# A change to a kernel

A Trainium2 kernel in raw Bass. Each change is traced through the code before it is run; then its result is given, and at the end why.

## The inputs

From the reference program:

~~~python
kernel_name = 'mk_macaron_d1_jaxref_r4_16e6c2'
_drawn_inputs = setup_inputs
def setup_inputs(seed: int=0):
    np.random.seed(seed)
    _w = jnp.asarray
    def _L0_attn_setup():
        import jax, jax.numpy as jnp
        import numpy as np
        B, T, C = (4, 1024, 256)
        H = 16
        LS = 64
        EPS = 1e-06
        def rmsnorm(x, w):
            xf = x.astype(jnp.float32)
            y = xf * jax.lax.rsqrt(jnp.mean(xf * xf, axis=-1, keepdims=True) + EPS)
            return y.astype(x.dtype) * w
        key = jax.random.key(seed)
        k1, k2, k3 = jax.random.split(key, 3)
        x = jax.random.normal(k1, (B, T, C), dtype=jnp.float32)
        w_qkv = jax.random.normal(k2, (C, 3 * C), dtype=jnp.float32) * (1.0 / np.sqrt(C))
        ln_w = jnp.ones((C,), dtype=jnp.float32)
        w_proj = jax.random.normal(k3, (C, C), dtype=jnp.float32) * (1.0 / np.sqrt(C))
        return {'x': x, 'w_qkv': w_qkv, 'ln_w': ln_w, 'w_proj': w_proj}
    _L0_attn_in = _L0_attn_setup()
    def _L0_ffn_setup():
        import jax, jax.numpy as jnp
        import numpy as np
        B, S, H = (4, 512, 256)
        E, K = (8, 2)
        I_R, I_S = (4 * H, 8 * H)
        CAP_FACTOR = 1.25
        SCALE = 1.0
        key = jax.random.key(seed)
        ks = jax.random.split(key, 9)
        std = 0.02
        return {'x': jax.random.normal(ks[0], (B, S, H), jnp.float32), 'router_w': std * jax.random.normal(ks[1], (E, H), jnp.float32), 'rg': std * jax.random.normal(ks[2], (E, H, I_R), jnp.float32), 'ru': std * jax.random.normal(ks[3], (E, H, I_R), jnp.float32), 'rd': std * jax.random.normal(ks[4], (E, I_R, H), jnp.float32), 'sg': std * jax.random.normal(ks[5], (H, I_S), jnp.float32), 'su': std * jax.random.normal(ks[6], (H, I_S), jnp.float32), 'sd': std * jax.random.normal(ks[7], (I_S, H), jnp.float32)}
    _L0_ffn_in = _L0_ffn_setup()
    _d = {'L0_attn_x': _L0_attn_in['x'], 'L0_attn_w_qkv': _L0_attn_in['w_qkv'], 'L0_attn_ln_w': _L0_attn_in['ln_w'], 'L0_attn_w_proj': _L0_attn_in['w_proj'], 'L0_ffn_router_w': _L0_ffn_in['router_w'], 'L0_ffn_rg': _L0_ffn_in['rg'], 'L0_ffn_ru': _L0_ffn_in['ru'], 'L0_ffn_rd': _L0_ffn_in['rd'], 'L0_ffn_sg': _L0_ffn_in['sg'], 'L0_ffn_su': _L0_ffn_in['su'], 'L0_ffn_sd': _L0_ffn_in['sd']}
    _x0 = _d['L0_attn_x']
    _d['L0_attn_x'] = jax.random.normal(jax.random.fold_in(jax.random.key(seed), 1), (2, 2048, 256), dtype=_x0.dtype)
    del _x0
    return _d
def setup_inputs(seed=0):
    import zlib
    import numpy as np
    out = dict(_drawn_inputs(seed))
    spreads = {'L0_attn_ln_w': (1.0, 0.2)}
    factors = {'L0_ffn_router_w': 3.758, 'L0_ffn_rg': 3.293, 'L0_ffn_ru': 3.254, 'L0_ffn_rd': 3.248}
    for name, (base, spread) in spreads.items():
        noise = np.random.default_rng([zlib.crc32(name.encode()), seed]).standard_normal(out[name].shape)
        drawn = base * np.exp(spread * noise) if base else spread * noise
        out[name] = jnp.asarray(drawn.astype(out[name].dtype))
    for name, factor in factors.items():
        out[name] = (out[name] * factor).astype(out[name].dtype)
    return out
~~~

## The kernel

This version passes the check below. Parts that the changes do not touch are left out, as marked.

~~~python
import math
from contextlib import ExitStack
import concourse.bass as bass
from concourse import mybir
F32 = mybir.dt.float32
F32R = mybir.dt.float32r
I32 = mybir.dt.int32
ALU = mybir.AluOpType
ACT = mybir.ActivationFunctionType
AX = mybir.AxisListType.X
P = 128
LN_EPS = 1e-5
# ... lines 13 to 15 left out
GROUP = 64
HD = 16
def wait(eng, semaphore, value):
    if value > 0:
        eng.wait_ge(semaphore, value)
def program(nc, x_in, w_qkv, ln_w, w_proj, router_w, rg, ru, rd, sg, su, sd, out):
    B, S, C = x_in.shape
    T = B * S
    E = router_w.shape[0]
    I = rg.shape[2]
# ... lines 26 to 28 left out
    KC = C // P
    NCH = I // P
    NT = T // P
    BT = 512 // P
    NB = T // 512
    SB = 512
    EBLOCK = (3 * P, CAP - 3 * P)
    ETILES = (EBLOCK[0] // P, EBLOCK[1] // P)
    MAXT = max(ETILES)
    NEB = 2 * E
    NH = C // HD
    assert C == 256 and KC == 2 and I == 1024 and SU == 2 and NCH == 8 and EBLOCK == (384, 256) and NB == 8
    PIECE = 2 * KC * P + C
    HALF_PIECE = PIECE // 2
    ROW = C + 1 + E
# ... lines 44 to 50 stand in the diff
    with ExitStack() as ctx:
        def dram(name, shape, dt):
            return nc.dram_tensor(name, shape, dt, kind="Internal").ap()
        def sb(name, shape, dt, on=ctx):
            return on.enter_context(nc.sbuf_tensor(name, shape, dt))
        def psum(name, shape):
            return ctx.enter_context(nc.psum_tensor(name, shape, F32))
        def sem(name):
# ... lines 59 to 64 stand in the diff
        x = sb("x", [P, NT, C], F32)
        start_mem = ExitStack()
        raw = sb("raw", [P, NCH, PIECE], F32, start_mem)
# ... lines 68 to 70 left out
        ident = sb("ident", [P, P], F32)
# ... lines 72 to 131 left out
        att = ExitStack()
        aw = sb("aw", [P, 2, KC, 4 * C], F32R, att)
        raw_att = ExitStack()
# ... lines 135 to 143 stand in the diff
        azh = sb("azh", [P, KC, P], F32R, att)
        azl = sb("azl", [P, KC, P], F32R, att)
        qk = sb("qk", [P, 2, C], F32, att)
        p_s = sb("p_s", [P, NH, GROUP], F32, att)
        smax = sb("smax", [P, NH], F32, att)
        ph = sb("ph", [P, NH // 2, P], F32R, att)
        pl = sb("pl", [P, NH // 2, P], F32R, att)
# ... lines 151 to 165 left out
        quad = psum("quad", [P, 2, 512])
        misc = psum("misc", [P, 2, 512])
        gate_p = [gate_up_p[:, 0, :], quad[:, 0, :]]
        up_p = [gate_up_p[:, 1, :], quad[:, 1, :]]
        names = """const x_l0 x_l1 gate_full silu_done up_full h_done hh_done down_done hl_done hl_fused h_last hh_last hl_last down_last added_last
            warm x_first ln_first ln_late first_rows first_t first_zh
            eo_done shared_added misc_full misc_free st_in0 st_in1 first_in0 first_in1 first_in2 first_in3 wh_done wh_half wl_done
# ... lines 173 to 181 stand in the diff
        FIRST_COUNT = [48, 48, 80, 80]
        FIRST_GROUP = [0, 1, 2, 2, 3, 3, 3, 3]
        FIRST_AT = {0: 2, 1: 4, 2: 6}
        first_bank = lambda h: misc[:, h, :].rearrange("p (k c) -> p k c", k=KC)
        first_half = lambda h: slice(h * SB // 2, (h + 1) * SB // 2)
# ... lines 187 to 190 left out
        scat = [sm["scat0"], sm["scat1"]]
        xr_in = [sm["xr_in0"], sm["xr_in1"]]
        sadd = [sm["sadd0"], sm["sadd1"]]
# ... lines 194 to 199 stand in the diff
            return FB * f + PH[phase] + b
        def chunk(f, phase, b, c):
            return NCH * blk(f, phase, b) + c
        BEHIND = 2
        LAST = chunk(1, "s1", NB - 1, NCH - 1)
        last_half = lambda h: slice(h * SB // 2, (h + 1) * SB // 2)
# ... lines 206 to 257 left out
        XB = NEB // 2
        SADD = (16 * ETILES[0], 16 * ETILES[1])
        FSTEPS = (NB + BEHIND) * NCH // 2
        LAG = {"stats": 4, "z": 5, "keys": 6, "probs": 7, "out": 8}
        assert NT + LAG["out"] == FSTEPS
        def fused_chunk(s):
            b, c = divmod(2 * s, NCH)
            return (0, "s1", b, c) if b < NB else (1, "s0", b - NB, c)
# ... lines 266 to 279 left out
        def tile_at(s, stage):
            t = s - LAG[stage]
            return t if 0 <= t < NT else None
# ... lines 283 to 286 left out
        def _(pe):
# ... lines 288 to 419 left out
            def z_transpose(t):
                pe.wait_ge(sm["a_zn"], t + 1)
                wait(pe, sm["a_qn"], t)
                wait(pe, sm["a_masked"], t - 1)
                for k in range(KC):
                    last = pe.transpose(quad[:, 0, k * P:(k + 1) * P], azn[:, k * P:(k + 1) * P], ident[:, :])
                last.then_inc(sm["a_t"], 1)
            def y_transpose(t):
                pe.wait_ge(sm["a_yn"], t + 1)
                for k in range(KC):
                    last = pe.transpose(quad[:, 1, k * P:(k + 1) * P], y_s[:, k * P:(k + 1) * P], ident[:, :])
                last.then_inc(sm["a_yt"], 1)
            def project(t):
                pe.wait_ge(sm["a_yl"], t + 1)
                split_product(quad[:, 1, C:2 * C], [(yh[:, k, :], yl[:, k, :], aw[:, 0, k, 3 * C:4 * C], aw[:, 1, k, 3 * C:4 * C])
                                                    for k in range(KC)], KC).then_inc(sm["a_x"], 1)
            def qkv(t, out):
                pe.wait_ge(sm["a_zl"], t + 1)
                wait(pe, sm["a_vl"], t)
                for dst, c0, c1, done in ((quad[:, 0, :], 0, 2 * C, "a_qk"), (quad[:, 1, 0:C], 2 * C, 3 * C, "a_v")):
                    if c0 and out is not None:
# ... lines 441 to 457 stand in the diff
                for j in range(NH // 2):
# ... lines 459 to 465 stand in the diff
                pe.wait_ge(sm["a_pl"], t + 1)
                pe.wait_ge(sm["a_vl"], t + 1)
                if keys is not None:
                    pe.wait_ge(sm["a_masked"], keys + 1)
                if out is not None:
                    pe.wait_ge(sm["a_o"], out + 1)
                q = t % VDEEP
                for j in range(NH // 2):
                    o = (j % 4) * P
                    pe.matmul(quad[:, j // 4, o:o + P], ph[:, j, :], vv[:, q, j, :, :].rearrange("p a c -> p (a c)"), start=True, stop=False)
                    last = pe.matmul(quad[:, j // 4, o:o + 64], pl[:, j, :], vv[:, q, j, 0, :], start=False, stop=True)
                last.then_inc(sm["a_y"], 1)
            def fused_step(s):
                f, phase, b, c = fused_chunk(s)
                z, keys, probs, out = (tile_at(s, stage) for stage in ("z", "keys", "probs", "out"))
                buf = buf_of(f, unit_of(phase, b))
                n = chunk(f, phase, b, c)
# ... lines 483 to 497 stand in the diff
                    z_transpose(z)
                if out is not None and not last_tiles:
                    y_transpose(out)
                loaded(f, phase, b, c)
                gate(n, b % 2, c, buf, SB)
                if out is not None and last_tiles:
                    y_transpose(out)
                if early_down:
# ... lines 506 to 514 stand in the diff
                    up(n, b % 2, c, buf, SB)
# ... lines 516 to 534 stand in the diff
                if any(block_at(pf, step, pb, c) is not None for step in ("T", "R", "M")):
                    wait(pe, sm["a_pl"], probs + 1 if probs is not None else upto(s, -LAG["probs"]))
                    prep(pf, pb, c)
                if c:
                    up(n + 1, b % 2, c + 1, buf, SB)
                if probs is not None:
                    values(probs, keys, out)
# ... lines 542 to 544 left out
                prep(pf, pb, c + 1)
            def fused():
# ... lines 547 to 552 stand in the diff
            def idle_products(n):
                for _ in range(n):
# ... lines 555 to 566 left out
            for landed, n in (("x_first", 2), ("ln_st", 2), ("ln_c", 1), ("ln_v", 3)):
                pe.wait_ge(sm[landed], 16 if landed == "x_first" else 1)
                idle_products(n)
            pe.wait_ge(sm["pool_const"], POOL_CONSTS)
# ... lines 571 to 588 left out
        def _(act):
# ... lines 590 to 640 left out
            def blocks(f, phase, todo):
                for b in todo:
                    ncol = EBLOCK[b % 2] if phase == "e" else SB
                    for c in range(NCH):
# ... lines 645 to 654 left out
                        if phase == "s0":
                            prep(f, b, c)
                        elif phase == "e":
                            if c in ROW_AT and b < NEB - 1:
# ... lines 659 to 674 stand in the diff
                for g in range(2):
                    for r in range(2):
                        src = quad[64 * g:64 * g + 64, 1, 0:C].rearrange("p (j r d) -> p j r d", r=2, d=HD)[:, :, r, :]
# ... lines 678 to 698 stand in the diff
                    nc.scalar.copy(yh[:, :, :], chunks(quad[:, 1, 0:C])).then_inc(sm["a_yh"], 1)
                if z is not None:
# ... lines 701 to 717 stand in the diff
                    values_high(z)
                if probs is not None:
# ... lines 720 to 728 stand in the diff
                    piece_high(1, 0, refill)
                h_high(n + 1, SB)
                if keys is not None:
                    act.wait_ge(sm["a_sub0"], keys + 1)
                    act.wait_ge(sm["a_sub1"], keys + 1)
                    nc.scalar.activation(p_s[:, :, :], p_s[:, :, :], ACT.Exp, scale=float(HD) ** -0.5).then_inc(sm["a_exp"], 1)
# ... lines 735 to 737 left out
            def fused():
                for s in range(FSTEPS):
                    if s == 2:
# ... lines 741 to 747 stand in the diff
            act.wait_ge(sm["r_in"], 16 * KC)
            nc.scalar.copy(router[:, :, 0, :], router_s[:, :, :]).then_inc(sm["rt_in"], 1)
            for h, done in ((0, "first_zh"), (1, "zh_done")):
                act.wait_ge(sm["misc_full" if h else "first_t"], 1)
                nc.scalar.copy(zh[:, 0, :, first_half(h)], first_bank(h)).then_inc(sm[done], 1)
# ... lines 753 to 760 left out
        def _(dve):
# ... lines 762 to 806 left out
                v.tensor_tensor(zl[:, b % 2, :, :], misc[:, :, :], zh[:, b % 2, :, :], ALU.subtract).then_inc(sm["misc_free"], 1)
# ... lines 808 to 822 left out
                v.tensor_reduce(lg[:, :, :], both, AX, ALU.add).then_inc(sm["misc_free"], 1)
# ... lines 824 to 917 left out
            def h_product(n, ncol):
                dve.wait_ge(sm["silu_done"], n + 1)
                dve.wait_ge(sm["up_full"], n + 1)
                if in_fused(n - 2):
                    wait_hl(dve, n - 2)
                v.tensor_tensor(h_s[:, n % 2, 0:ncol], up_p[bank_of(n)][:, 0:ncol], sg_s[:, n % 2, 0:ncol], ALU.mult).then_inc(sm["h_done"], 1)
# ... lines 924 to 1001 left out
            pairs = misc[:, :, :].rearrange("p b (j c) -> p (b j) c", c=P)
            def stats(t):
                m = t % 2
                dve.wait_ge(sm["shared_added"], shared_count(0, "s1", t // BT))
                v.bn_stats(ast[:, :], xtile(t)).then_inc(sm["av"], 1)
                dve.wait_ge(sm["av"], 3 * t + 1)
                v.bn_aggr(amv[:, m, :], ast[:, :]).then_inc(sm["av"], 1)
                dve.wait_ge(sm["av"], 3 * t + 2)
                v.tensor_scalar(ave[:, m:m + 1], amv[:, m, 1:2], LN_EPS, None, ALU.add).then_inc(sm["av"], 1)
            def normal(t):
                m = t % 2
                dve.wait_ge(sm["a_rs"], t + 1)
                wait(dve, sm["a_t"], t)
                v.tensor_scalar(azn[:, :], xtile(t), amv[:, m, 0:1], ard[:, m:m + 1], ALU.subtract, ALU.mult).then_inc(sm["a_zn"], 1)
            def values_low(t):
                dve.wait_ge(sm["a_vh"], t + 1)
                q = t % VDEEP
                for g in range(2):
                    for r in range(2):
                        src = quad[64 * g:64 * g + 64, 1, 0:C].rearrange("p (j r d) -> p j r d", r=2, d=HD)[:, :, r, :]
                        o = 32 * g + HD * r
                        rows = slice(64 * r, 64 * r + 64)
                        last = v.tensor_tensor(vv[rows, q, :, 1, o:o + HD], src, vv[rows, q, :, 0, o:o + HD], ALU.subtract)
# ... lines 1025 to 1035 stand in the diff
                v.tensor_tensor(p_s[:, :, :], quad[:, :, :].rearrange("p b (h c) -> p (b h) c", c=GROUP),
                                causal[:, :].unsqueeze(1).broadcast_to([P, NH, GROUP]), ALU.add).then_inc(sm["a_masked"], 1)
            def highest(t):
                dve.wait_ge(sm["a_masked"], t + 1)
                wait(dve, sm["a_sub0"], t)
                v.tensor_reduce(smax[:, :], p_s[:, :, :], AX, ALU.max).then_inc(sm["a_max"], 1)
            def subtracted(t):
                dve.wait_ge(sm["a_max"], t + 1)
                v.tensor_tensor(p_s[:, HALF:NH, :], p_s[:, HALF:NH, :],
                                smax[:, HALF:NH].unsqueeze(2).broadcast_to([P, NH - HALF, GROUP]), ALU.subtract).then_inc(sm["a_sub1"], 1)
            def outputs(t):
                dve.wait_ge(sm["a_y"], t + 1)
                wait(dve, sm["a_yt"], t)
                yp = quad[:, :, :].rearrange("p b (j a c) -> p (b j) c a", a=2, c=64)
                for g in range(2):
                    rows = slice(64 * g, 64 * g + 64)
                    last = v.tensor_reduce(y_s[rows, :].rearrange("p (j c) -> p j c", c=2 * HD), yp[rows, :, 32 * g:32 * g + 32, :], AX, ALU.add)
                last.then_inc(sm["a_ysum"], 1)
                dve.wait_ge(sm["a_rden"], t + 1)
                dve.wait_ge(sm["a_ysum"], t + 1)
                y_heads = y_s[:, :].rearrange("p (h d) -> p h d", d=HD)
                v.tensor_tensor(y_heads, y_heads, rden[:, :].unsqueeze(2).broadcast_to([P, NH, HD]), ALU.mult).then_inc(sm["a_yn"], 1)
# ... lines 1058 to 1064 left out
                v.tensor_reduce(den_a[:, :], p_s[:, :, :], AX, ALU.add).then_inc(sm["a_den"], 1)
# ... lines 1066 to 1072 left out
            def fused_step(s):
                f, phase, b, c = fused_chunk(s)
                z, keys, probs, out, ahead = (tile_at(s, stage) for stage in ("z", "keys", "probs", "out", "stats"))
                n = chunk(f, phase, b, c)
                draining = z is None and out is not None
                if out is not None:
                    dve.wait_ge(sm["a_yh"], out + 1)
                    v.tensor_tensor(yl[:, :, :], chunks(quad[:, 1, 0:C]), yh[:, :, :], ALU.subtract).then_inc(sm["a_yl"], 1)
                if ahead is not None and c:
                    stats(ahead)
                if z is not None:
                    dve.wait_ge(sm["a_zh"], z + 1)
                    v.tensor_tensor(azl[:, :, :], chunks(quad[:, 0, 0:C]), azh[:, :, :], ALU.subtract).then_inc(sm["a_zl"], 1)
# ... lines 1086 to 1098 left out
                if out is not None:
                    dve.wait_ge(sm["a_x"], out + 1)
                    v.tensor_tensor(xtile(out), quad[:, 1, C:2 * C], xtile(out), ALU.add).then_inc(sm["a_o"], 1)
                if probs is not None and c and not draining:
# ... lines 1103 to 1112 stand in the diff
                    h_product(n, SB)
                if ahead is not None and c == 0:
                    normal(ahead)
                if probs is not None:
                    inverse_sums(probs)
                if z is not None:
# ... lines 1119 to 1135 stand in the diff
                if draining:
                    others(s - 1, 1)
                if keys is not None:
# ... lines 1139 to 1149 left out
            def fused():
                for s in range(FSTEPS):
                    if s == 2:
                        dve.wait_ge(sm["aw_h"], 1)
                        v.tensor_tensor(aw[:, 1, :, :], aw_s[:, :, :], aw[:, 0, :, :], ALU.subtract).then_inc(sm["aw_l"], 1)
                    if s == LAG["z"]:
                        dve.wait_ge(sm["a_const"], 1)
                    fused_step(s)
                others(FSTEPS - 1, 0)
                others(FSTEPS - 1, 1)
# ... lines 1160 to 1219 left out
                v.scalar_tensor_tensor(out=xs, in0=out_p[:, h, :], scalar=0.5, in1=xs, op0=ALU.mult, op1=ALU.add).then_inc(sm["added_last"], 1)
        @block.gpsimd
        def _(pool):
# ... lines 1223 to 1236 left out
            for row in range(0, P, GROUP):
                own = causal[row:row + GROUP, :]
# ... lines 1239 to 1243 left out
            for dst, src, args in ((tok[:, :], itok[:, 0:NT], dict(pattern=[[P, NT]], base=0, channel_multiplier=1)),
                                   (prio[:, :, :], tile_expert(NT), dict(pattern=[[0, BT], [-1, E]], base=E, channel_multiplier=0)),
                                   (base[:, :, :], tile_expert(2 * NT), dict(pattern=[[0, BT], [CAP, E]], base=0, channel_multiplier=0))):
                then(g.iota(src, **args))
                then(g.tensor_copy(dst, src))
# ... lines 1249 to 1269 stand in the diff
                g.memset(vv[:, :, :, :, :].bitcast(F32), 0.0).then_inc(sm["a_const"], 1)
                pool.wait_ge(sm["a_const"], 1)
            def root(t):
                m = t % 2
                pool.wait_ge(sm["av"], 3 * t + 3)
                g.tensor_tensor(ard[:, m:m + 1], ave[:, m:m + 1], mhalf[:, 0:1], ALU.pow).then_inc(sm["a_rs"], 1)
            def piece_low(j):
                pool.wait_ge(sm["wh_done"], piece_of(1, 0, j) + 1)
                w = W[buf_of(1, 0)]
                g.tensor_tensor(w[:, 1, j, :], stage[:, j % 2, :], w[:, 0, j, :], ALU.subtract).then_inc(sm["wl_done"], 1)
            def fused_step(s):
                f, phase, b, c = fused_chunk(s)
                z, keys, ahead = (tile_at(s, stage) for stage in ("z", "keys", "stats"))
                n = chunk(f, phase, b, c)
                if ahead is not None:
                    root(ahead)
                if z is not None:
# ... lines 1287 to 1298 stand in the diff
                                    smax[:, 0:HALF].unsqueeze(2).broadcast_to([P, HALF, GROUP]), ALU.subtract).then_inc(sm["a_sub0"], 1)
                refill = c - 2 if phase == "s1" and b == NB - 1 else c + NCH - 2 if phase == "s0" and b == 0 else -1
# ... lines 1301 to 1376 left out
        def _(sp):
            def load_piece(f, u, j):
                p = piece_of(f, u, j)
                if p >= NCH + 2:
                    sp.wait_ge(sm["wl_done"], p - 1)
                if 1 <= u <= E:
                    e = u - 1
                    rows = lambda w: w[e].rearrange("(k p) i -> p k i", p=P)[:, :, j * P:(j + 1) * P]
                    gate, up, down = rows(rg), rows(ru), rd[e, j * P:(j + 1) * P, :]
                else:
                    i0 = (0 if u == 0 else NCH) + j
                    rows = lambda w: w.rearrange("(k p) i -> p k i", p=P)[:, :, i0 * P:(i0 + 1) * P]
                    gate, up, down = rows(sg), rows(su), sd[i0 * P:(i0 + 1) * P, :]
                st_ = stage[:, j % 2, :]
                sp.dma_start(st_[:, 0:KC * P].rearrange("p (k i) -> p k i", k=KC), gate).then_inc(st_in[j % 2], 16)
                sp.dma_start(st_[:, KC * P:2 * KC * P].rearrange("p (k i) -> p k i", k=KC), up).then_inc(st_in[j % 2], 16)
                sp.dma_start(st_[:, 2 * KC * P:PIECE], down).then_inc(st_in[j % 2], 16)
            def save_z(f, b):
                sp.wait_ge(sm["misc_free"], use[(f, "T", "s0", b)] + 1)
                cols = slice(b * SB, (b + 1) * SB)
                sp.dma_start(zh_d[:, :, cols], zh[:, b % 2, :, :].bitcast(F32)).then_inc(zsv[b % 2], 16)
                sp.dma_start(zl_d[:, :, cols], zl[:, b % 2, :, :].bitcast(F32)).then_inc(zsv[b % 2], 16)
            def load_z(f, phase, b):
                sp.wait_ge(sm["up_full"], NCH * (blk(f, phase, b) - 1))
                sp.wait_ge(zsv[b % 2], 32 * (NB // 2 * f + b // 2 + 1))
                cols = slice(b * SB, (b + 1) * SB)
                sp.dma_start(zh[:, b % 2, :, :].bitcast(F32), zh_d[:, :, cols]).then_inc(zin[b % 2], 16)
                sp.dma_start(zl[:, b % 2, :, :].bitcast(F32), zl_d[:, :, cols]).then_inc(zin[b % 2], 16)
            def load_rows(f, b):
                par, n = b % 2, ETILES[b % 2]
                if b >= 2:
                    sp.wait_ge(sm["misc_free"], use[(f, "T", "e", b - 2, KC - 1)] + 1)
# ... lines 1409 to 1411 left out
            def save_base(f, b):
                sp.wait_ge(sm["shared_added"], shared_count(f, "s0", b))
                sp.dma_start(y_rows[f][:, BT * b:BT * b + BT, :], x[:, BT * b:BT * b + BT, :]).then_inc(y_sv[b % 2], 16)
            def save_out(b):
                sp.wait_ge(sm["shared_added"], shared_count(1, "s1", b))
                sp.dma_start(out_rows[:, BT * b:BT * b + BT, :], x[:, BT * b:BT * b + BT, :]).then_inc(o_sv[b % 2], 16)
            def load_x(b):
                wait(sp, x_l[b % 2], 16 * (b // 2))
                sp.dma_start(x[:, BT * b:BT * b + BT, :], x_rows[:, BT * b:BT * b + BT, :]).then_inc(x_l[b % 2], 16)
            def load_sums(f, b):
                wait(sp, xs_in[b % 2], 16 * (NB // 2 * f + b // 2))
                sp.dma_start(x[:, BT * b:BT * b + BT, :], y_rows[f][:, BT * b:BT * b + BT, :]).then_inc(xs_in[b % 2], 16)
            INIT_TILES = E * CAP // P // NB
# ... lines 1425 to 1432 stand in the diff
                    if b < NB - 1:
                        save_z(f, b + 1)
                    if f == 0 and 4 + b < NB:
                        load_x(4 + b)
                    if b:
                        save_base(f, b - 1)
# ... lines 1439 to 1442 left out
            def expert_phase(f):
                for b in range(NEB):
                    if b + 2 < NEB:
                        load_rows(f, b + 2)
                    for jj in range(NCH // 2):
                        load_piece(f, 2 + b // 2, NCH // 2 * (b % 2) + jj)
                        if b == NEB - 1 and jj == 1:
                            load_z(f, "s1", 0)
                        if b == 0 and jj == 0:
                            save_base(f, NB - 1)
                    if f == 0 and b < NB:
# ... lines 1454 to 1464 stand in the diff
                    load_sums(f, b)
# ... lines 1466 to 1483 stand in the diff
                sp.dma_start(st_[:, 0:KC * P].rearrange("p (k i) -> p k i", k=KC), rows(sg)).then_inc(first_in[j], 16)
                sp.dma_start(st_[:, KC * P:2 * KC * P].rearrange("p (k i) -> p k i", k=KC), rows(su)).then_inc(first_in[j], 16)
                sp.dma_start(st_[:, 2 * KC * P:PIECE], sd[j * P:(j + 1) * P, :]).then_inc(first_in[j], 16)
            for h, landed in ((0, sm["x_first"]), (1, x_l[0])):
                sp.dma_start(x[:, 2 * h:2 * h + 2, :], x_rows[:, 2 * h:2 * h + 2, :]).then_inc(landed, 16)
# ... lines 1489 to 1492 left out
            def first_pieces(a, b, landed):
                for k in range(KC):
                    for o, w in ((0, sg), (KC * P, su)):
                        sp.dma_start(raw[:, a:b, o + k * P:o + (k + 1) * P],
                                     w[k * P:(k + 1) * P, a * P:b * P].rearrange("p (j i) -> p j i", i=P)).then_inc(landed, 16)
                sp.dma_start(raw[:, a:b, 2 * KC * P:PIECE],
                             sd[a * P:b * P, :].rearrange("(j p) c -> p j c", p=P)).then_inc(landed, 16)
# ... lines 1500 to 1505 left out
            sp.wait_ge(sm["pool_const"], POOL_CONSTS)
# ... lines 1507 to 1513 left out
            for f in range(2):
                if f == 0:
# ... lines 1516 to 1522 stand in the diff
        "L0_ffn_rd", "L0_ffn_sg", "L0_ffn_su", "L0_ffn_sd"]
_OUT = ((2, 2048, 256), "float32")
# ... lines 1525 to 1539 left out
~~~

## The check

Each version is built for the chip and then run in the instruction-level simulator with its race detector on. The run must end, and the outputs must be finite and agree with the reference within bounds. A version can fail by a data race, a semaphore race, a deadlock, NaN or inf, wrong values, a read of memory that it has not written, or a refusal by the build. The simulator fills memory that was never written with NaN and refuses most reads of bytes that still belong to an earlier tile.

## Change 1, to the kernel above

~~~diff
--- before.py
+++ after.py
@@ -44,7 +44,8 @@
     UNITS = SU + E
     FB = SU * NB + NEB
     VDEEP = 3
-    QKROWS = 64 + 3 * HD
+    PARTS = 4
+    HALF_HEADS = C // P * 4
     MAXSLOT = E * CAP - 1
     x_rows = x_in.rearrange("b s c -> (b s) c").rearrange("(t p) c -> p t c", p=P)
     out_rows = out.rearrange("b s c -> (b s) c").rearrange("(t p) c -> p t c", p=P)
@@ -59,6 +60,7 @@
             return ctx.enter_context(nc.semaphore(name))
         zh_d = dram("zh_d", [P, KC, T], F32)
         zl_d = dram("zl_d", [P, KC, T], F32)
+        heads_d = dram("heads_d", [2, 2, HALF_HEADS, PARTS, HD, C], F32)
         slots_d = [dram(f"slots{f}_d", [E * CAP, ROW], F32) for f in range(2)]
         y_d = [dram(f"y{f}_d", [T, C], F32) for f in range(2)]
         y_rows = [y.rearrange("(t p) c -> p t c", p=P) for y in y_d]
@@ -135,9 +137,9 @@
         aw_s = sb("aw_s", [P, KC, 4 * C], F32, raw_att)
         raw_att.close()
         k_t = sb("k_t", [P, NH // 2, 2, P], F32R, att)
-        q_t = sb("q_t", [P, NH // 2, 2, P], F32R, att)
-        qcat = sb("qcat", [P, NH, 64], F32, att)
-        kcat = sb("kcat", [P, NH, 64], F32, att)
+        q_t = sb("q_t", [P, NH // 2, 3, GROUP], F32R, att)
+        qkh = sb("qkh", [P, 2, C], F32R, att)
+        qkl = sb("qkl", [P, 2, C], F32R, att)
         lnw = sb("lnw", [P, C], F32, att)
         vv = sb("vv", [P, VDEEP, NH // 2, 2, 64], F32R, att)
         azn = sb("azn", [P, C], F32, att)
@@ -173,9 +175,9 @@
             ln_st ln_a ln_b ln_c ln_v ln_r ln_m ln_var ln_rstd ln_z zh_done zsv0 zsv1 zin0 zin1 r_in rt rt_in rt_mask rt_gap rt_exp
             rt_slot rt_rows scat0 scat1 xr_in0 xr_in1 meta_done
             sadd0 sadd1 y_sv0 y_sv1 xs_in0 xs_in1 o_sv0 o_sv1 init
-            aw_in aw_h aw_l av a_zn a_rs a_qke a_qr a_sub0 a_sub1 a_t a_zh a_zl a_qk a_v a_sq a_qn a_qc a_qlo a_qt a_qe a_s
-            a_exp a_pt a_ph a_pl a_vh a_vl a_y a_yn a_yt a_yh a_yl a_o a_x a_pad a_const a_ke0 a_ke1 a_kt
-            a_masked a_ysum a_max a_rden a_den pool_const""".split()
+            aw_in aw_h aw_l av a_zn a_rs a_qke a_qr a_sub0 a_sub1 a_t a_zh a_zl a_qk a_v a_sq a_qn a_s
+            a_exp a_pt a_ph a_pl a_vh a_vl a_y a_yn a_yt a_yh a_yl a_o a_x a_pad a_const a_qkt a_qkh a_qkl
+            qkh_sv0 qkh_sv1 qkl_sv0 qkl_sv1 q_in0 q_in1 k_in0 k_in1 a_masked a_ysum a_max a_rden a_den pool_const""".split()
         sm = {n: sem(n) for n in names}
         W = [w0, w1]
         first_in = [sm["first_in0"], sm["first_in1"], sm["first_in2"], sm["first_in3"]]
@@ -194,6 +196,10 @@
         y_sv = [sm["y_sv0"], sm["y_sv1"]]
         xs_in = [sm["xs_in0"], sm["xs_in1"]]
         o_sv = [sm["o_sv0"], sm["o_sv1"]]
+        qkh_sv = [sm["qkh_sv0"], sm["qkh_sv1"]]
+        qkl_sv = [sm["qkl_sv0"], sm["qkl_sv1"]]
+        q_in = [sm["q_in0"], sm["q_in1"]]
+        k_in = [sm["k_in0"], sm["k_in1"]]
         PH = {"s0": 0, "e": NB, "s1": NB + NEB}
         LEN = {"s0": NB, "e": NEB, "s1": NB}
         def blk(f, phase, b):
@@ -441,17 +447,25 @@
                         pe.wait_ge(sm["a_o"], out + 1)
                     split_product(dst, [(azh[:, k, :], azl[:, k, :], aw[:, 0, k, c0:c1], aw[:, 1, k, c0:c1])
                                         for k in range(KC)], KC).then_inc(sm[done], 1)
-            def pair_transposes(src, rows, done):
+            def head_transposes(t):
+                pe.wait_ge(sm["a_qn"], t + 1)
+                for j in range(2):
+                    for k in range(KC):
+                        o = j * C + k * P
+                        last = pe.transpose(quad[:, 0, o:o + P], qk[:, j, k * P:(k + 1) * P], ident[:, :])
+                last.then_inc(sm["a_qkt"], 1)
+            def prob_transposes(t):
+                pe.wait_ge(sm["a_exp"], t + 1)
+                wait(pe, sm["a_pl"], t)
                 for j in range(NH // 2):
-                    last = pe.transpose(misc[0:rows, j // 4, (j % 4) * P:(j % 4 + 1) * P],
-                                        src[:, 2 * j:2 * j + 2, :].rearrange("p h d -> p (h d)")[:, 0:rows], ident[:, :])
-                last.then_inc(sm[done], 1)
+                    last = pe.transpose(misc[:, j // 4, (j % 4) * P:(j % 4 + 1) * P],
+                                        p_s[:, 2 * j:2 * j + 2, :].rearrange("p h d -> p (h d)"), ident[:, :])
+                last.then_inc(sm["a_pt"], 1)
             def scores(t, z, out):
-                pe.wait_ge(sm["a_qe"], t + 1)
-                pe.wait_ge(sm["a_ke0"], t + 1)
-                pe.wait_ge(sm["a_ke1"], t + 1)
+                pe.wait_ge(q_in[t % 2], 32 * (t // 2 + 1))
+                pe.wait_ge(k_in[t % 2], 32 * (t // 2 + 1))
                 if z is not None:
-                    pe.wait_ge(sm["a_qn"], z + 1)
+                    pe.wait_ge(sm["a_qkl"], z + 1)
                     pe.wait_ge(sm["a_vl"], z + 1)
                 if out is not None:
                     pe.wait_ge(sm["a_o"], out + 1)
@@ -459,7 +473,8 @@
                     o = (j % 4) * P
                     for g, rows in ((1, P), (0, GROUP + 2)):
                         own = slice(GROUP * g, GROUP * g + GROUP)
-                        last = pe.matmul(quad[0:rows, j // 4, o:o + P].rearrange("p (r c) -> p r c", r=2), q_t[:, j, g, 0:rows],
+                        last = pe.matmul(quad[0:rows, j // 4, o:o + P].rearrange("p (r c) -> p r c", r=2),
+                                         q_t[:, j, g:g + 2, :].rearrange("p a c -> p (a c)")[:, 0:rows],
                                          k_t[:, j, :, own], start=(g == 1), stop=True, skip_group_check=(g == 0))
                 last.then_inc(sm["a_s"], 1)
             def values(t, keys, out):
@@ -483,15 +498,9 @@
                 pf, pb = prep_block(f, phase, b)
                 uses = [u for (uf, *key), u in use.items() if uf == 1 and key[0] in "TRM" and key[1] != "e"
                         and (STEPS_OF[1][key[-1]]["M" if key[0] == "M" else key[0]] < (pb, c))]
-                if uses:
-                    pe.wait_ge(sm["misc_free"], max(uses) + 1)
                 if c == 0:
                     ready(f, phase, b)
                 last_tiles, early_down = z is None, z is None or out is None or c == 0
-                if keys is not None:
-                    pe.wait_ge(sm["a_qlo"], keys + 1)
-                    wait(pe, sm["a_pl"], keys - 1)
-                    pair_transposes(qcat, QKROWS, "a_qt")
                 if z is not None:
                     if out is not None:
                         pe.wait_ge(sm["a_ysum"], out + 1)
@@ -506,9 +515,6 @@
                     down_of(*chunk_before(f, phase, b, c))
                 if out is not None:
                     project(out)
-                if keys is not None:
-                    pe.wait_ge(sm["a_qe"], keys + 1)
-                    pair_transposes(kcat, QKROWS, "a_kt")
                 if z is not None:
                     qkv(z, out)
                 if early_down:
@@ -516,19 +522,16 @@
                 else:
                     down_of(*chunk_before(f, phase, b, c))
                 if probs is not None:
-                    pe.wait_ge(sm["a_exp"], probs + 1)
-                    wait(pe, sm["a_pl"], probs)
-                    if keys is not None:
-                        pe.wait_ge(sm["a_ke0"], keys + 1)
-                        pe.wait_ge(sm["a_ke1"], keys + 1)
-                    pair_transposes(p_s, P, "a_pt")
+                    if uses:
+                        pe.wait_ge(sm["misc_free"], max(uses) + 1)
+                    prob_transposes(probs)
                 if not early_down:
                     up(n, b % 2, c, buf, SB)
-                if keys is not None and c and out is not None:
-                    scores(keys, z, out)
+                if z is not None:
+                    head_transposes(z)
                 loaded(f, phase, b, c + 1)
                 gate(n + 1, b % 2, c + 1, buf, SB)
-                if keys is not None and (c == 0 or out is None):
+                if keys is not None:
                     scores(keys, z, out)
                 if c == 0:
                     up(n + 1, b % 2, c + 1, buf, SB)
@@ -547,6 +550,7 @@
                 for s in range(FSTEPS):
                     if s == LAG["z"]:
                         pe.wait_ge(sm["aw_l"], 1)
+                        pe.wait_ge(sm["a_pad"], 3)
                         pe.wait_ge(sm["eo_done"], NEB)
                     fused_step(s)
                 pe.wait_ge(sm["a_o"], NT)
@@ -659,16 +663,12 @@
                                 row_high(f, b + 1, ROW_AT[c])
                             half_high(f, b, c)
             chunks = lambda ap: ap.rearrange("p (k c) -> p k c", k=KC)
-            heads = lambda ap: ap.rearrange("p (h d) -> p h d", d=HD)
             pairs = misc[:, :, :].rearrange("p b (j c) -> p (b j) c", c=P)
-            high = lambda ap: ap.bitcast(F32R)
-            def queries(t, g):
-                own = slice(GROUP * g, GROUP * g + GROUP)
-                act.wait_ge(sm["a_qt"], t + 1)
-                wait(act, sm["a_s"], t)
-                last = nc.scalar.copy(q_t[0:QKROWS, :, g, own], pairs[0:QKROWS, :, own])
-                if g:
-                    last.then_inc(sm["a_qe"], 1)
+            def heads_high(t):
+                act.wait_ge(sm["a_qkt"], t + 1)
+                if t:
+                    act.wait_ge(qkh_sv[(t - 1) % 2], 64 * ((t - 1) // 2 + 1))
+                nc.scalar.copy(qkh[:, :, :], quad[:, 0, :].rearrange("p (j c) -> p j c", j=2)).then_inc(sm["a_qkh"], 1)
             def values_high(t):
                 act.wait_ge(sm["a_v"], t + 1)
                 wait(act, sm["a_y"], t + 1 - VDEEP)
@@ -678,21 +678,12 @@
                         o = 32 * g + HD * r
                         last = nc.scalar.copy(vv[64 * r:64 * r + 64, t % VDEEP, :, 0, o:o + HD], src)
                 last.then_inc(sm["a_vh"], 1)
-            def twin(t):
-                act.wait_ge(sm["a_qn"], t + 1)
-                wait(act, sm["a_kt"], t)
-                for dst, q, apart in ((qcat, 0, HD), (kcat, 1, 2 * HD)):
-                    twice = dst[:, :, 0:2 * apart].rearrange("p h (n d) -> p h n d", d=apart)[:, :, :, 0:HD]
-                    last = nc.scalar.copy(high(twice), heads(qk[:, q, :]).unsqueeze(2).broadcast_to([P, NH, 2, HD]))
-                last.then_inc(sm["a_qc"], 1)
             def fused_step(s):
                 f, phase, b, c = fused_chunk(s)
                 z, keys, probs, out = (tile_at(s, stage) for stage in ("z", "keys", "probs", "out"))
                 n = chunk(f, phase, b, c)
                 pf, pb = prep_block(f, phase, b)
                 refill = c - 2 if phase == "s1" and b == NB - 1 else c + NCH - 2 if phase == "s0" and b == 0 else -1
-                if keys is not None:
-                    queries(keys, 0)
                 if out is not None:
                     act.wait_ge(sm["a_yt"], out + 1)
                     wait(act, sm["a_x"], out)
@@ -701,17 +692,11 @@
                     act.wait_ge(sm["a_t"], z + 1)
                     wait(act, sm["a_v"], z)
                     nc.scalar.copy(azh[:, :, :], chunks(quad[:, 0, 0:C])).then_inc(sm["a_zh"], 1)
-                if keys is not None:
-                    queries(keys, 1)
                 silu(n, SB)
-                if keys is not None:
-                    act.wait_ge(sm["a_kt"], keys + 1)
-                    wait(act, sm["a_s"], keys)
-                    nc.scalar.copy(k_t[0:64, :, 0, :], pairs[0:64]).then_inc(sm["a_ke0"], 1)
                 if z is not None:
                     act.wait_ge(sm["a_qk"], z + 1)
                     wait(act, sm["a_qke"], z)
-                    wait(act, sm["a_qlo"], z)
+                    wait(act, sm["a_qkt"], z)
                     for j in range(2):
                         nc.scalar.activation(qk[:, j, :], quad[:, 0, j * C:(j + 1) * C], ACT.Square,
                                              accum_out=ssq[:, j:j + 1]).then_inc(sm["a_sq"], 1)
@@ -720,9 +705,9 @@
                     act.wait_ge(sm["a_pt"], probs + 1)
                     wait(act, sm["a_y"], probs)
                     nc.scalar.copy(ph[:, :, :], pairs).then_inc(sm["a_ph"], 1)
+                if z is not None:
+                    heads_high(z)
                 h_high(n, SB)
-                if z is not None:
-                    twin(z)
                 silu(n + 1, SB)
                 prep(pf, pb, c)
                 if 0 <= refill < NCH:
@@ -741,7 +726,7 @@
                         act.wait_ge(sm["aw_in"], 48)
                         nc.scalar.copy(aw[:, 0, :, :], aw_s[:, :, :]).then_inc(sm["aw_h"], 1)
                     if s == LAG["z"]:
-                        act.wait_ge(sm["a_pad"], 9)
+                        act.wait_ge(sm["a_pad"], 3)
                         act.wait_ge(sm["a_const"], 1)
                     fused_step(s)
             first_high(0)
@@ -1025,11 +1010,17 @@
                 last.then_inc(sm["a_vl"], 1)
             def qk_normal(t):
                 dve.wait_ge(sm["a_qr"], t + 1)
-                wait(dve, sm["a_qlo"], t)
+                wait(dve, sm["a_qkt"], t)
                 for j in range(2):
                     last = v.scalar_tensor_tensor(out=qk[:, j, :], in0=quad[:, 0, j * C:(j + 1) * C], scalar=qkr[:, j:j + 1],
                                                   in1=lnw[:, :], op0=ALU.mult, op1=ALU.mult)
                 last.then_inc(sm["a_qn"], 1)
+            def heads_low(t):
+                dve.wait_ge(sm["a_qkh"], t + 1)
+                if t:
+                    dve.wait_ge(qkl_sv[(t - 1) % 2], 64 * ((t - 1) // 2 + 1))
+                v.tensor_tensor(qkl[:, :, :], quad[:, 0, :].rearrange("p (j c) -> p j c", j=2), qkh[:, :, :],
+                                ALU.subtract).then_inc(sm["a_qkl"], 1)
             def masked(t):
                 dve.wait_ge(sm["a_s"], t + 1)
                 wait(dve, sm["a_pt"], t)
@@ -1103,10 +1094,6 @@
                     row_sums(probs)
                 if ahead is not None and c == 0:
                     stats(ahead)
-                if keys is not None:
-                    dve.wait_ge(sm["a_kt"], keys + 1)
-                    wait(dve, sm["a_s"], keys)
-                    v.tensor_copy(k_t[64:128, :, 1, :], pairs[64:128]).then_inc(sm["a_ke1"], 1)
                 if probs is not None and c and draining:
                     row_sums(probs)
                 if z is None and out is None:
@@ -1119,17 +1106,14 @@
                     dve.wait_ge(sm["a_sq"], 2 * z + 2)
                     wait(dve, sm["a_qr"], z)
                     v.tensor_scalar(qke[:, :], ssq[:, :], 1.0 / C, RMS_EPS, ALU.mult, ALU.add).then_inc(sm["a_qke"], 1)
-                    if keys is None:
-                        h_product(n, SB)
-                    if c:
-                        values_low(z)
                     qk_normal(z)
-                    if c == 0:
-                        values_low(z)
+                    values_low(z)
                 if not draining:
                     others(s - 1, 1)
-                if keys is not None or draining:
+                if z is not None or draining:
                     h_product(n, SB)
+                if z is not None:
+                    heads_low(z)
                 if probs is not None:
                     dve.wait_ge(sm["a_ph"], probs + 1)
                     v.tensor_tensor(pl[:, :, :], pairs, ph[:, :, :], ALU.subtract).then_inc(sm["a_pl"], 1)
@@ -1249,21 +1233,12 @@
             assert k[0] == POOL_CONSTS, k[0]
             def attention_pads():
                 pool.wait_ge(sm["aw_l"], 1)
-                g.memset(qcat[:, :, 3 * HD:64], 0.0).then_inc(sm["a_pad"], 1)
-                g.memset(kcat[:, :, 3 * HD:64], 0.0).then_inc(sm["a_pad"], 1)
-                g.memset(q_t[:, :, 0, GROUP:P].bitcast(F32), 0.0).then_inc(sm["a_pad"], 1)
-                g.memset(q_t[:, :, 1, 0:GROUP].bitcast(F32), 0.0).then_inc(sm["a_pad"], 1)
-                pool.wait_ge(sm["a_pad"], 4)
+                g.memset(q_t[:, :, 1, :].bitcast(F32), 0.0).then_inc(sm["a_pad"], 1)
+                pool.wait_ge(sm["a_pad"], 1)
                 g.memset(k_t[0:64, :, 1, :].bitcast(F32), 0.0).then_inc(sm["a_pad"], 1)
-                pool.wait_ge(sm["a_pad"], 5)
+                pool.wait_ge(sm["a_pad"], 2)
                 g.memset(k_t[64:128, :, 0, :].bitcast(F32), 0.0).then_inc(sm["a_pad"], 1)
-                pool.wait_ge(sm["a_pad"], 6)
-                g.memset(k_t[96:128, :, 1, :].bitcast(F32), 0.0).then_inc(sm["a_pad"], 1)
-                pool.wait_ge(sm["a_pad"], 7)
-                g.memset(q_t[96:128, :, 0, 0:GROUP].bitcast(F32), 0.0).then_inc(sm["a_pad"], 1)
-                pool.wait_ge(sm["a_pad"], 8)
-                g.memset(q_t[96:128, :, 1, GROUP:P].bitcast(F32), 0.0).then_inc(sm["a_pad"], 1)
-                pool.wait_ge(sm["a_pad"], 9)
+                pool.wait_ge(sm["a_pad"], 3)
             def attention_consts():
                 for par in range(2):
                     pool.wait_ge(sadd[par], SADD[par] * XB)
@@ -1287,12 +1262,6 @@
                     pool.wait_ge(sm["a_qke"], z + 1)
                     g.tensor_tensor(qkr[:, :], qke[:, :], mhalf[:, 0:2], ALU.pow).then_inc(sm["a_qr"], 1)
                 prep_fused(s)
-                if z is not None:
-                    pool.wait_ge(sm["a_qc"], z + 1)
-                    heads = lambda ap: ap.rearrange("p (h d) -> p h d", d=HD)
-                    g.tensor_tensor(qcat[:, :, 2 * HD:3 * HD].bitcast(F32R), heads(qk[:, 0, :]), qcat[:, :, 0:HD], ALU.subtract)
-                    g.tensor_tensor(kcat[:, :, HD:2 * HD].bitcast(F32R), heads(qk[:, 1, :]), kcat[:, :, 0:HD],
-                                    ALU.subtract).then_inc(sm["a_qlo"], 1)
                 if keys is not None:
                     pool.wait_ge(sm["a_max"], keys + 1)
                     g.tensor_tensor(p_s[:, 0:HALF, :], p_s[:, 0:HALF, :],
@@ -1425,8 +1394,74 @@
             def init_slots(f, i):
                 sp.dma_start(slots_d[f].rearrange("(t p) c -> p t c", p=P)[:, i * INIT_TILES:(i + 1) * INIT_TILES, :],
                              empty[:, :].unsqueeze(1).broadcast_to([P, INIT_TILES, ROW])).then_inc(sm["init"], 16)
+            def save_heads(t, src, done, landed, parts):
+                par = t % 2
+                sp.wait_ge(done, t + 1)
+                if t >= 2:
+                    sp.wait_ge(q_in[par], 32 * (t // 2))
+                    sp.wait_ge(k_in[par], 32 * (t // 2))
+                for j in range(2):
+                    for part in parts[j]:
+                        sp.dma_start(heads_d[par, j, :, part, :, :],
+                                     src[:, j, :].bitcast(F32)).then_inc(landed[par], 16)
+            def load_heads(t):
+                par = t % 2
+                sp.wait_ge(qkh_sv[par], 64 * (t // 2 + 1))
+                sp.wait_ge(qkl_sv[par], 64 * (t // 2 + 1))
+                sp.wait_ge(sm["a_pad"], 3)
+                wait(sp, sm["a_s"], t)
+                rows = heads_d[par].rearrange("q h a d t -> q (h a d) t")
+                for r in range(2):
+                    mine = rows[1].rearrange("(m r p) (c t) -> r p c m t", r=2, p=GROUP, c=KC)[r]
+                    sp.dma_start(k_t[GROUP * r:GROUP * r + GROUP, :, r, :].rearrange("p (c m) t -> p c m t", c=KC).bitcast(F32),
+                                 mine).then_inc(k_in[par], 16)
+                for g in range(2):
+                    mine = rows[0].rearrange("(m p) (c g t) -> g p c m t", p=P, c=KC, g=2)[g]
+                    sp.dma_start(q_t[:, :, 2 * g, :].rearrange("p (c m) t -> p c m t", c=KC).bitcast(F32),
+                                 mine).then_inc(q_in[par], 16)
+            def fused():
+                load_z(0, "s1", 1)
+                sp.wait_ge(sm["down_done"], NCH * blk(0, "s1", 0))
+                sp.dma_start(aw_s[:, :, 0:3 * C], w_qkv.rearrange("(k p) d -> p k d", p=P)).then_inc(sm["aw_in"], 16)
+                sp.dma_start(aw_s[:, :, 3 * C:4 * C], w_proj.rearrange("(k p) d -> p k d", p=P)).then_inc(sm["aw_in"], 16)
+                sp.dma_start(lnw[:, :], ln_w.rearrange("(a c) -> a c", a=1).broadcast_to([P, C])).then_inc(sm["aw_in"], 16)
+                for par in range(2):
+                    sp.wait_ge(sadd[par], SADD[par] * XB)
+                for b in range(NB):
+                    load_sums(0, b)
+                for s in range(FSTEPS):
+                    f, phase, b, c = fused_chunk(s)
+                    if phase == "s1" and c == 0 and 1 <= b < NB - 1:
+                        load_z(0, "s1", b + 1)
+                    if phase == "s1" and b == NB - 1:
+                        if c == 4:
+                            save_z(1, 0)
+                        if c < 2:
+                            load_piece(1, 0, 0)
+                            load_piece(1, 0, 1)
+                        elif c > 2:
+                            load_piece(1, 0, c - 2)
+                            load_piece(1, 0, c - 1)
+                    if phase == "s0" and b == 0:
+                        if c == 0:
+                            load_piece(1, 0, NCH - 2)
+                            load_piece(1, 0, NCH - 1)
+                        if c == 4:
+                            save_z(1, 1)
+                    if phase == "s0" and b == 1:
+                        if c == 2:
+                            save_base(1, 0)
+                        if c == 4:
+                            save_z(1, 2)
+                    z = tile_at(s, "z")
+                    if z is not None:
+                        save_heads(z, qkh, sm["a_qkh"], qkh_sv, ((0, 2), (0, 1)))
+                        save_heads(z, qkl, sm["a_qkl"], qkl_sv, ((1, 3), (2, 3)))
+                        load_heads(z)
             def shared_phase_0(f):
                 for b in range(NB):
+                    if f and b < BEHIND:
+                        continue
                     for (pb, c), j in PIECE_AT[f].items():
                         if pb == b and (f or j >= 2):
                             load_piece(f, 1, j)
@@ -1454,11 +1489,6 @@
                         init_slots(1, b)
             def shared_phase_1(f):
                 load_z(f, "s1", 1)
-                if f == 0:
-                    sp.wait_ge(sm["down_done"], NCH * blk(0, "s1", 0))
-                    sp.dma_start(aw_s[:, :, 0:3 * C], w_qkv.rearrange("(k p) d -> p k d", p=P)).then_inc(sm["aw_in"], 16)
-                    sp.dma_start(aw_s[:, :, 3 * C:4 * C], w_proj.rearrange("(k p) d -> p k d", p=P)).then_inc(sm["aw_in"], 16)
-                    sp.dma_start(lnw[:, :], ln_w.rearrange("(a c) -> a c", a=1).broadcast_to([P, C])).then_inc(sm["aw_in"], 16)
                 for par in range(2):
                     sp.wait_ge(sadd[par], SADD[par] * XB * (f + 1))
                 for b in range(NB):
@@ -1466,18 +1496,12 @@
                 for b in range(NB):
                     if b + 1 < NB and b:
                         load_z(f, "s1", b + 1)
-                    if f == 0 and b == NB - 1:
-                        for j in range(NCH):
-                            load_piece(1, 0, j)
-                            if j == 2:
-                                save_z(1, 0)
-                    if f == 1 and b:
+                    if b:
                         save_out(b - 1)
-                if f == 1:
-                    for h in range(2):
-                        t = BT * (NB - 1) + 2 * h
-                        sp.wait_ge(sm["added_last"], h + 1)
-                        sp.dma_start(out_rows[:, t:t + 2, :], x[:, t:t + 2, :]).then_inc(o_sv[(NB - 1) % 2], 16)
+                for h in range(2):
+                    t = BT * (NB - 1) + 2 * h
+                    sp.wait_ge(sm["added_last"], h + 1)
+                    sp.dma_start(out_rows[:, t:t + 2, :], x[:, t:t + 2, :]).then_inc(o_sv[(NB - 1) % 2], 16)
             def first_piece(j):
                 st_ = raw[:, j, :]
                 rows = lambda w: w.rearrange("(k p) i -> p k i", p=P)[:, :, j * P:(j + 1) * P]
@@ -1516,7 +1540,10 @@
                     save_z(f, 0)
                 shared_phase_0(f)
                 expert_phase(f)
-                shared_phase_1(f)
+                if f == 0:
+                    fused()
+                else:
+                    shared_phase_1(f)
             for par in range(2):
                 sp.wait_ge(o_sv[par], 16 * (NB // 2 + par))
 _INS = ["L0_attn_x", "L0_attn_w_qkv", "L0_attn_ln_w", "L0_attn_w_proj", "L0_ffn_router_w", "L0_ffn_rg", "L0_ffn_ru",
~~~

### Trace

1. Diff in order.
 - Constants: `PARTS = 4`, `HALF_HEADS = 8`.
 - DRAM `heads_d` [2,2,8,4,16,256].
 - SBUF: `qcat` and `kcat` go; `q_t` becomes [P,8,3,64]; `qkh` and `qkl` [P,2,256] arrive.
 - Semaphores: `a_qkt`, `a_qkh`, `a_qkl`, and parity pairs `qkh_sv`, `qkl_sv`, `q_in`, `k_in`.
 - PE: `head_transposes` into quad bank 0; `prob_transposes` into misc; `scores` waits on loads; the `misc_free` wait moves.
 - ACT: `heads_high` replaces `queries`, `twin` and the `k_t` copy.
 - DVE: `heads_low` replaces the other `k_t` copy; `h_product` moves.
 - Pool: three pads instead of nine; the low-part subtractions go.
 - SP: `save_heads`, `load_heads`, `fused`; the shared phases are split.

2. Space. `qcat` and `kcat` free 8192 bytes per partition. `q_t` falls from 8192 to 6144, and `qkh` plus `qkl` add 4096. Net 6144 bytes less. `aw_s` is 2·1024·4 = 8192 bytes, exactly `k_t` (8·2·128·4), so `lnw`, loaded early, does not fall under `aw_s`. `lnw` and all later tiles shift down 6144 bytes. Which expert tiles lay there is in left-out lines, so this stays open.

3. Layout of the saves. `head_transposes` puts channel p of chunk k at partition p, tokens at `j*C + k*P`. `heads_d[par, j, :, part, :, :]` is [8,16,256] against `src[:, j, :]` [128,256]; channel 16h+d goes to head h, depth d, column chunk·128+token. Both sides have 32768 elements, but the ranks differ. Does the builder accept that? The Trainium skill does not say; it warns of SBUF patterns whose later dims step whole partitions. The written SBUF operand has the partition in dim 0. The risk remains.

4. Layout of the loads. Row = 64h + 16a + d. `"(m r p) (c t)"` with r=2, p=64 gives h = 2m+r, and destination pair c·4+m matches `"p (c m) t -> p c m t"`; both are [64,2,4,128]. The q load gives [128,2,4,64] on both sides, into slots 0 and 2. These have four dims on the DRAM side, while other printed DMAs have at most three; no printed rule forbids four.

5. Arithmetic. Saves `((0, 2), (0, 1))` put qh in parts 0,2 and kh in 0,1; `((1, 3), (2, 3))` put ql in 1,3 and kl in 2,3. The four parts multiply as qh·kh, ql·kh, qh·kl, ql·kl: the full product, 64 rows per head. For g=1, `q_t[:, j, 1:3]` is [0, q1], 128 columns; for g=0, `[q0, 0]` cut to 66. The g=1 matmul starts and sets the bits, and g=0 adds rows 0 to 63 to zeros. The wrong-head quarter of `k_t` is zero by the pads, and slot 1 of `q_t` too. Each byte has a writer before the first score: `load_heads` and PE both wait for `a_pad` 3.

6. Counts. Four saves of each source give 64 per tile; `heads_high` at t=1 waits `qkh_sv[0]` ≥ 64, at t=2 `qkh_sv[1]` ≥ 64, at t=31 `qkh_sv[0]` ≥ 1024 (tile 30 is the 16th even tile). Loads add 32 to `k_in` and 32 to `q_in`; PE at t=0 waits 32, at t=31 waits 512. The full increments are awaited, as the Trainium skill's DMA page requires for landed data.

7. DRAM reuse: could the saves of t=2 overwrite parity 0 while tile 0 is being loaded? `sp.wait_ge(q_in[par], 32 * (t // 2))` and the `k_in` wait shut that off. In SBUF, `load_heads(t)` waits `a_s` ≥ t, so the scores of t-1 have finished with `q_t` and `k_t`.

8. PSUM bank 0. `head_transposes` waits `a_qn`, which follows the squares and the scaling. ACT then reads under `a_qkt`, and DVE under `a_qkh`. `scores` waits `a_qkl` and `a_vl` of z before writing both banks. For step 37, z is None, but the previous `scores` already waited for tile 31's `heads_low`. No two engines meet in the bank.

9. Overwrites of `qk`: both the squares and `qk_normal` wait `a_qkt` ≥ t, replacing `a_qlo`. That is the new last reader.

10. Misc. With `qcat` and `kcat` transposes gone, only probabilities and prep use it in the steps with attention tiles. The moved `misc_free` wait stands directly before `prob_transposes`, and prep still waits `a_pl`.

11. `h_product(n)` per step: s<5 has z and out None, taken by the early branch; s=5..36 has z; s=37..39 is draining. It runs exactly once in each.

12. Progress, middle step. PE runs qkv, probability transposes, up, head transposes, gate n+1, scores. ACT runs squares, `values_high`, `ph`, `heads_high`, `h_high`. DVE runs `qk_normal`, `values_low`, `others`, `h_product`, `heads_low`. DVE's `others(s - 1, 1)` needs only PE work before the moved wait. The circle does not close.

13. Does SP block on `save_z` ahead of needed saves? At s=34 it waits for block 1's T. If T lies in PE step 34, DVE frees it by step 35 before needing tile 29's load, since `masked(29)` comes later. If T lay at step 35, it would follow `scores(29)` on PE and lock. STEPS_OF is left out; `save_z(1, 0)` at c=4 has the same dependence.

14. Pieces: 0,1 at c=0; none at c=2; 2,3 at c=4; 4,5 at c=6; 6,7 in the next block. Refill uses 0 at c=2, 2 at c=4, 4 at c=6, 6 next. Aligned. Skipping `b < BEHIND` in `shared_phase_0(1)` is covered by explicit `save_z(1,1)`, `save_z(1,2)`, `save_base(1,0)`; any PIECE_AT[1] entry for those blocks cannot be seen. `save_base(1,0)` is at s=37, where z is already None, so it delays no heads.

15. Weighing. No printed line yields a race, an unwritten read or a wrong product. What remains is a build refusal over DMA shapes or dims, and a hang through unseen prep positions. The riskiest new access is the read of `heads_d`, closed by the `qkh_sv` and `qkl_sv` waits. The forecast is a pass, with moderate confidence.

Verdict before the run: it passes the check (chance of passing: 69 in 100).

### Result

The version passed the check. It also gave the right result on a Trainium2 chip.

## Why change 1 passed

A near version failed with a data race:

~~~text
RaceCondition: Serialization hazard (Pool instruction with Q7 core 0 writing SBUF partitions 64-79 then Pool instruction with Q7 core 4 writing SBUF partitions 64-79): the earlier instruction is Pool instruction #146 and engine Pool is only synchronized with Pool instructions through #145 when the current instruction issues; two Q7 cores both reading, or both writing, the same 16 SBUF partitions at the same time can corrupt data and hang the Pool engine (seen on trn2 hardware). Make the Pool engine wait for the earlier instruction's completion before it issues the current one.
Earlier instruction:
[cut]
~~~

From that version to this one:

~~~diff
--- before.py
+++ after.py
@@ -1239,4 +1239,5 @@
                 pool.wait_ge(sm["a_pad"], 2)
                 g.memset(k_t[64:128, :, 0, :].bitcast(F32), 0.0).then_inc(sm["a_pad"], 1)
+                pool.wait_ge(sm["a_pad"], 3)
             def attention_consts():
                 for par in range(2):
~~~

The easiest place to break was the last pad on Pool. `g.memset(k_t[64:128, :, 0, :].bitcast(F32), 0.0)` starts at partition 64. Q7 cores are counted from an operand's start partition, so core 0 writes partitions 64-79. In a Pool instruction whose operand starts at partition 0, core 4 writes those partitions.

The message states the deciding rule: two Q7 cores must not both write, or both read, the same 16 partitions at once, and Pool must wait for the earlier completion. The GPSIMD skill page agrees that consecutive Pool instructions are no barrier between cores.

The line that keeps this right is `pool.wait_ge(sm["a_pad"], 3)` after that memset. The near version lacked only this line, and the simulator reported core 0 then core 4 writing 64-79, with Pool synchronized one instruction short. The earlier instruction is therefore likely this memset. The later one is likely a full-height write such as `g.memset(vv[:, :, :, :, :].bitcast(F32), 0.0)`, but the message is cut there. The `a_pad` waits on PE, ACT and SP do not hold Pool's next instruction. Before the change, `pool.wait_ge(sm["a_pad"], 9)` closed the pad sequence. The near version on a chip: not run.

The trace in hindsight. The forecast was right, but no step examined Pool's own waits, where the near version broke. Steps 6 to 9, with the counts and the PSUM and `qk` ordering, carried it.

Step 5, "wrong-head quarter of `k_t`": the pads zero two quarters, `k_t[0:64, :, 1, :]` and `k_t[64:128, :, 0, :]`. That step used `a_pad` 3 only for PE and SP. The other numbers recount correctly, among them 6144 bytes, 1024, 512 and steps 37 to 39.

Steps 2, 12, 13 and 14 rested partly on left-out lines. The pass settles the doubts on DMA ranks and dims (steps 3 and 4), the space overlap, the `save_z` lock and the skipped blocks for this program.

To carry over. When a change rewrites a run of Pool instructions on partial partition ranges, count the Q7 cores from each operand's start partition and check that Pool itself waits for the last one before its next instruction, even where other engines already wait on the same semaphore.
